# Graph layer: attention, routed experts, edge filter messages, and dense expert mixture

A Trainium2 kernel in raw Bass, and a series of changes to it. Each change is traced through the code, then its result is given.

The kernel runs one instruction stream per engine, and explicit semaphores order them: SP issues plain loads and stores, Pool the indirect gathers and scatters, the tensor engine matmuls and transposes, and the scalar and vector engines the elementwise work. It processes 3125 nodes as 25 tiles of 125 rows, with an attention stage, eight routed experts, an edge stage and eight dense experts. The edge stage takes 53125 edges in 85 chunks of five tiles: `gather` reads rows of `xn_d`, the engines form and sum messages, and `scatter` accumulates them into five copies of `agg_d`. Five folds then load these copies into `part`, add them on the vector engine and transpose the sum on the tensor engine. Most working buffers are doubled and indexed by `b`, and waits on counts computed from the loop index keep a buffer from being overwritten before its last reader.

## The inputs

The reference program's inputs, by name, type and shape:

~~~text
x: float32 [3125, 256]
src: int32 [53125]
dst: int32 [53125]
edge_attr_20: float32 [53125, 20]
L0_gnn_weight: float32 [256, 256]
L0_gnn_attn_l: float32 [4, 64]
L0_gnn_attn_r: float32 [4, 64]
L0_ffn_gate_w: float32 [256, 8]
L0_ffn_gate_b: float32 [8]
L0_ffn_w1: float32 [8, 256, 1024]
L0_ffn_b1: float32 [8, 1024]
L0_ffn_w2: float32 [8, 1024, 256]
L0_ffn_b2: float32 [8, 256]
L1_gnn_Wf1: float32 [20, 256]
L1_gnn_bf1: float32 [256]
L1_gnn_Wf2: float32 [256, 256]
L1_gnn_bf2: float32 [256]
L1_gnn_Wu1: float32 [256, 256]
L1_gnn_bu1: float32 [256]
L1_gnn_Wu2: float32 [256, 256]
L1_gnn_bu2: float32 [256]
L1_gnn_gamma: float32 [256]
L1_gnn_beta: float32 [256]
L1_ffn_Wr: float32 [256, 8]
L1_ffn_br: float32 [8]
L1_ffn_W1: float32 [8, 256, 256]
L1_ffn_b1: float32 [8, 256]
L1_ffn_g1: float32 [8, 256]
L1_ffn_be1: float32 [8, 256]
L1_ffn_m1: float32 [8, 256]
L1_ffn_v1: float32 [8, 256]
L1_ffn_W2: float32 [8, 256, 256]
L1_ffn_b2: float32 [8, 256]
L1_ffn_g2: float32 [8, 256]
L1_ffn_be2: float32 [8, 256]
L1_ffn_m2: float32 [8, 256]
L1_ffn_v2: float32 [8, 256]
L1_ffn_Wo: float32 [8, 256, 256]
L1_ffn_bo: float32 [8, 256]
~~~

## The kernel

This version passes the check below. Parts that the changes do not touch are left out, as marked.

~~~python
from contextlib import ExitStack
import numpy as np
import concourse.bass as bass
from concourse import mybir
F32 = mybir.dt.float32
I32 = mybir.dt.int32
ALU = mybir.AluOpType
ACT = mybir.ActivationFunctionType
AX_X = mybir.AxisListType.X
N_NODES, D = 3125, 256
P = 125
TILES = N_NODES // P
HALF = 128
KD = D // HALF
LN_EPS = 1e-5
HEADS, HEAD_D = 4, 64
TAB = D + 2 * HEADS
LEAK = 0.01
EXPERTS = 8
FF = 1024
FC = FF // HALF
CAP = 489
SLOTS = 512
ROW_TILES = SLOTS // HALF
LAST_ROWS = CAP - (ROW_TILES - 1) * HALF
DROPPED = 2 * EXPERTS * SLOTS
FLT_MAX = 3.4028234663852886e38
BIG = 10000.0
N_EDGES = 53125
N_RBF = 20
E_TILES = N_EDGES // P
GROUP = 5
CHUNKS = E_TILES // GROUP
CE = GROUP * P
CUT = 3 * P
PIECES = ((0, CUT), (CUT, CE))
AGG_ROWS = N_NODES + P
BN_EPS = 1e-5
FOLD = 5
FOLDS = TILES // FOLD
BN2_EPS = 1e-3
TOK = 4
STEPS = [(s, min(TOK, TILES - s)) for s in range(0, TILES, TOK)]
CHAN = ["bf1", "bu1", "bu2", "gamma", "beta"]
PAIR = ["b1", "g1", "be1", "m1", "v1", "b2", "g2", "be2", "m2", "v2"]
CH_AT = {n: KD * k for k, n in enumerate(CHAN)}
PAIR_AT = {n: KD * len(CHAN) + k * EXPERTS * KD for k, n in enumerate(PAIR)}
FFB1_AT = KD * len(CHAN) + len(PAIR) * EXPERTS * KD
N_CHAN = FFB1_AT + EXPERTS * FC
ROW_AT = {"attn_l": 0, "attn_r": D, "bf2": 2 * D, "b2": 3 * D,
          "gate_b": (3 + EXPERTS) * D, "br": (3 + EXPERTS) * D + EXPERTS}
N_ROW = (3 + EXPERTS) * D + 2 * EXPERTS
class Tally:
    def __init__(self, sem):
        self.sem, self.n = sem, 0
    def inc(self, instruction, by=1):
        self.n += by
        instruction.then_inc(self.sem, by)
        return self.n
def build(nc, A, out):
    with ExitStack() as ctx:
        def sb(name, shape, dt=F32):
            return ctx.enter_context(nc.sbuf_tensor(name, shape, dt))
        def sem(name):
            return ctx.enter_context(nc.semaphore(name))
        def dram(name, shape):
            return nc.dram_tensor(name, shape, F32).ap()
        bank = [ctx.enter_context(nc.psum_tensor(f"bank{i}", [128, 512], F32)) for i in range(8)]
# ... lines 69 to 117 left out
        def carve(at, parts, *shape):
            size = int(np.prod(shape))
            v = arena[0:parts, at:at + size]
            if len(shape) == 2:
                v = v.rearrange("p (a b) -> p a b", b=shape[1])
            elif len(shape) == 3:
                v = v.rearrange("p (a b c) -> p a b c", b=shape[1], c=shape[2])
            return v
# ... lines 126 to 195 left out
        y_gathered = sem("y_gathered")
        x2_ready = sem("x2_ready")
        xn_stored = sem("xn_stored")
        srow_in = [sem(f"srow_in{b}") for b in range(2)]
        attr_in = [sem(f"attr_in{b}") for b in range(2)]
        same_ready = sem("same_ready")
        sidx_ready = sem("sidx_ready")
        gidx_ready = sem("gidx_ready")
        e1_mm = sem("e1_mm")
        e1_silu = sem("e1_silu")
        e2_mm = sem("e2_mm")
        filt_ready = sem("filt_ready")
        msg_ready = sem("msg_ready")
        sum_mm = sem("sum_mm")
        sum_copied = sem("sum_copied")
        xg_in = [[sem(f"xg_in{b}_{t}") for t in range(GROUP)] for b in range(2)]
        added = [sem(f"added{t}") for t in range(GROUP)]
        edge_chain = sem("edge_chain")
        part_in = [sem(f"part_in{b}") for b in range(2)]
        agg_ready = sem("agg_ready")
        agg_turned = sem("agg_turned")
        agg_copied = sem("agg_copied")
        u_mm = sem("u_mm")
# ... lines 219 to 234 left out
        bo_added = sem("bo_added")
        aff_var = sem("aff_var")
        aff_std = sem("aff_std")
        aff_ready = sem("aff_ready")
        dw_in = [sem(f"dw_in{b}") for b in range(2)]
        d1_mm = sem("d1_mm")
        d1_act = sem("d1_act")
        d2_mm = sem("d2_mm")
        d2_act = sem("d2_act")
        d3_mm = sem("d3_mm")
        d3_added = sem("d3_added")
        stored = sem("stored")
        def ff1_bank(e, b, f):
            return bank[2 + (b * FC + f) % 4]
        block = ctx.enter_context(nc.Block())
        def waits(eng, constant, *needs):
            needs = [(s, v if isinstance(v, int) else eng.snap(v)) for s, v in needs]
            eng.wait_ge(*constant)
            for s, v in needs:
                eng.wait_ge(s, v)
        NS = len(STEPS)
        D3 = TILES
        @block.sync
        def _(sp):
            sp.dma_start(x[:], A["x"].rearrange("(p t) d -> p t d", t=TILES)).then_inc(x_in, 16)
            sp.dma_start(rows[:], A["rows"].partition_broadcast(HALF)).then_inc(vec_in, 16)
            sp.dma_start(waug[:, :, 0:D], A["gnn_w"].rearrange("(k p) d -> p k d", p=HALF)).then_inc(gnn_w_in, 16)
            sp.dma_start(chan[:], A["chan"]).then_inc(vec_in, 16)
            sp.dma_start(e0src[:], A["src"][0:N_NODES].rearrange("(p t) -> p t", t=TILES)).then_inc(idx_in, 16)
            sp.dma_start(e0dst[:], A["dst"][0:N_NODES].rearrange("(p t) -> p t", t=TILES)).then_inc(idx_in, 16)
            sp.dma_start(src_col[:], A["src_col"]).then_inc(idx_in, 16)
            sp.dma_start(dst_col[:], A["dst_col"]).then_inc(idx_in, 16)
            sp.dma_start(gate_w[:], A["gate_w"].rearrange("(k p) e -> p k e", p=HALF)).then_inc(small_w_in, 16)
# ... lines 268 to 277 left out
            for i, q in zq:
                lo, hi = q * 1024, min((q + 1) * 1024, AGG_ROWS)
                n = (hi - lo) // 128 if hi - lo == 1024 else 0
                if n:
                    sp.dma_start(agg_d[i][lo:hi, :].rearrange("(p r) d -> p (r d)", p=128),
                                 zeros[:]).then_inc(zero_filled, 16)
                else:
                    sp.dma_start(agg_d[i][lo:hi, :].rearrange("(p r) d -> p (r d)", r=2),
                                 zeros[0:(hi - lo) // 2, 0:2 * D]).then_inc(zero_filled, 16)
            sp.wait_ge(tab_copied, TILES)
            sp.dma_start(tab_d.rearrange("(p t) c -> p t c", t=TILES), tab[:]).then_inc(tab_stored, 16)
            sp.dma_start(al_d.rearrange("(p t) c -> p t c", t=TILES),
                         tab[:, :, D:D + HEADS]).then_inc(tab_stored, 16)
            def expert_loads(e, b, n, warm):
                if warm:
                    waits(sp, (scattered, 16 * TILES), (ff1_mm, (e - 1) * FC), (ff2_mm, (e - 1) * ROW_TILES))
                sp.dma_start(w1[b], A["w1"][bass.ds(e, 1)].rearrange("o (k p) f -> p (o k) f", p=HALF)).then_inc(ffw_in[b], 16)
                sp.dma_start(w2[b], A["w2"][bass.ds(e, 1)].rearrange("o (k p) f -> p (o k) f", p=HALF)).then_inc(ffw_in[b], 16)
            def expert_rows(e, b, warm):
                if warm:
                    sp.wait_ge(b_turned, (e - 1) * KD)
                sp.dma_start(brow[b], buf_d[bass.ds(e * SLOTS, SLOTS), :].rearrange("(j p) d -> p j d", p=128)).then_inc(brow_in[b], 16)
            def expert_store(e, b):
                sp.wait_ge(ff2_bias, (e + 1) * ROW_TILES)
                full = (ROW_TILES - 1) * HALF
                sp.dma_start(ybuf_d[bass.ds(e * CAP, full), :].rearrange("(j p) d -> p j d", p=128),
                             yrow[b][:, 0:ROW_TILES - 1, :]).then_inc(y_stored[b], 16)
                sp.dma_start(ybuf_d[bass.ds(e * CAP + full, LAST_ROWS), :],
                             yrow[b][0:LAST_ROWS, ROW_TILES - 1, :]).then_inc(y_stored[b], 16)
            sp.wait_ge(att_shift, 1)
            for b in range(2):
                expert_loads(b, b, 0, False)
            sp.wait_ge(scattered, 16 * TILES)
            sp.wait_ge(tab_gathered, 16 * 2 * TILES)
            for b in range(2):
                expert_rows(b, b, False)
            with sp.Fori(0, EXPERTS // 2 - 1) as i:
                for b in range(2):
                    expert_loads(i * 2 + 2 + b, b, 0, True)
                    expert_rows(i * 2 + 2 + b, b, True)
                    expert_store(i * 2 + b, b)
            for b in range(2):
                expert_store(EXPERTS - 2 + b, b)
            sp.wait_ge(ln_tile[2], TILES)
            sp.dma_start(xn_d.rearrange("(p t) d -> p t d", t=TILES), xn[:]).then_inc(xn_stored, 16)
            def edge_loads(c, b, warm):
                if warm:
                    sp.wait_ge(same_ready, c - 1)
                    sp.wait_ge(e1_mm, 4 * (c - 1))
                sp.dma_start(srow[b].rearrange("p g e -> p (g e)"),
                             A["src"][bass.ds(c * CE, CE)].partition_broadcast(P)).then_inc(srow_in[b], 16)
                sp.dma_start(attr[b], A["rbf_t"][:, bass.ds(c * CE, CE)]).then_inc(attr_in[b], 16)
            sp.wait_ge(x2_ready, FOLDS)
            for c in range(2):
                edge_loads(c, c, False)
            with sp.Fori(1, CHUNKS // 2) as i:
                for b in range(2):
                    edge_loads(i * 2 + b, b, True)
            edge_loads(CHUNKS - 1, 0, True)
            for i in range(GROUP):
                sp.wait_ge(added[i], 16 * CHUNKS)
            for f in range(FOLDS):
                if f >= 2:
                    sp.wait_ge(agg_turned, (f - 1) * FOLD)
                for i in range(GROUP):
                    src = agg_d[i][0:N_NODES, :].rearrange("(p t) d -> p t d", t=TILES)
                    sp.dma_start(part[f % 2][i], src[:, f * FOLD:(f + 1) * FOLD, :]).then_inc(part_in[f % 2], 16)
            def dense_loads(e, b, warm):
                if warm:
                    sp.wait_ge(d3_mm, (e - 1) * D3)
                for j, name in enumerate(("dw1", "dw2", "dwo")):
                    sp.dma_start(dw[b][:, j * KD:(j + 1) * KD, :],
                                 A[name][bass.ds(e, 1)].rearrange("o (k p) d -> p (o k) d", p=HALF)).then_inc(dw_in[b], 16)
            sp.wait_ge(h_ready, FOLDS * 2 * KD)
            for b in range(2):
                dense_loads(b, b, False)
            with sp.Fori(0, EXPERTS // 2 - 1) as i:
                for b in range(2):
                    dense_loads(i * 2 + 2 + b, b, True)
            sp.wait_ge(d3_added, EXPERTS * D3)
            sp.dma_start(out.rearrange("(p t) d -> p t d", t=TILES), x[:]).then_inc(stored, 16)
            sp.wait_ge(stored, 16)
        @block.gpsimd
        def _(pool):
# ... lines 362 to 389 left out
            for t in range(TILES):
                pool.indirect_dma_start(buf_d, bass.IndirectOffsetOnAxis(ap=slot_i[:, t:t + 1], axis=0), xn[:, t, :], None,
                                        bounds_check=EXPERTS * SLOTS - 1, oob_is_err=False).then_inc(scattered, 16)
            pool.wait_ge(slots_ready, 2)
            for b in range(2):
                pool.wait_ge(y_stored[b], EXPERTS // 2 * 32)
            for t in range(TILES):
                pool.indirect_dma_start(yg[:, t, :], None, ybuf_d, bass.IndirectOffsetOnAxis(ap=row_i[:, t:t + 1], axis=0)).then_inc(y_gathered, 16)
            def copy_gather_indices(c, b, warm):
                if warm:
                    for t in range(GROUP):
                        pool.wait_ge(xg_in[b][t], (c // 2) * 16 if isinstance(c, int) else (c - b) * 8)
                pool.tensor_copy(gidx[b][:], dst_col[:, bass.ds(c * GROUP, GROUP)]).then_inc(gidx_ready, 1)
            def gather(c, b, t, warm):
                waits(pool, (xn_stored, 16), (gidx_ready, c + 1), *([(msg_ready, (c - 2) * GROUP + t + 1)] if warm else []))
                pool.indirect_dma_start(xg[b][:, t, :], None, xn_d, bass.IndirectOffsetOnAxis(ap=gidx[b][:, t:t + 1], axis=0)).then_inc(xg_in[b][t], 16)
            def scatter(c, b, t, warm):
                waits(pool, (xn_stored, 16), (sidx_ready, c + 1), (sum_copied, c * GROUP + t + 1), *([(added[t], c * 16)] if warm else []))
                pool.indirect_dma_start(agg_d[t], bass.IndirectOffsetOnAxis(ap=sidx[b][:, t:t + 1], axis=0), summed[b][:, t, :], None,
                                        compute_op=ALU.add).then_inc(added[t], 16)
            def edge_chunk(c, b, last=False):
                if not last:
                    warm_next = not isinstance(c, int) or c >= 1
                    copy_gather_indices(c + 1, 1 - b, warm_next)
                for t in range(GROUP):
                    if not last:
                        gather(c + 1, 1 - b, t, warm_next)
                    scatter(c, b, t, not isinstance(c, int) or c >= 1)
            pool.wait_ge(x2_ready, FOLDS)
            copy_gather_indices(0, 0, False)
            for t in range(GROUP):
                gather(0, 0, t, False)
            for c in range(2):
                edge_chunk(c, c)
            with pool.Fori(1, CHUNKS // 2) as i:
                for b in range(2):
                    edge_chunk(i * 2 + b, b)
            edge_chunk(CHUNKS - 1, 0, last=True)
        @block.tensor
        def _(pe):
            pe.wait_ge(consts_ready, 4)
            def turn(k, t, src):
                pe.wait_ge(ln_tile[LN_OF[k]], t + 1)
                if t >= 2:
                    pe.wait_ge(turned_copied[k], t - 1)
                for j in range(KD):
                    ins = pe.transpose(bank[t % 2][:, j * P:(j + 1) * P], src[:, t, j * HALF:(j + 1) * HALF], ident[0:P, 0:P])
                ins.then_inc(turned[k], 1)
            LN_OF = (0, 1, 3)
            pe.wait_ge(waug_ready, 1)
            def table(t):
                pe.wait_ge(turned_copied[0], t + 1)
                if t >= 2:
                    pe.wait_ge(tab_copied, t - 1)
                for k in range(KD):
                    ins = pe.matmul(bank[2 + t % 2][0:P, 0:TAB], xT[:, k, t * P:(t + 1) * P], waug[:, k, :], start=k == 0, stop=k == KD - 1)
                ins.then_inc(tab_mm, 1)
# ... lines 447 to 451 left out
            def gate(k, t, w, done):
                pe.wait_ge(turned_copied[k], t + 1)
                for j in range(KD):
                    ins = pe.matmul(bank[4][0:P, t * EXPERTS:(t + 1) * EXPERTS], xT[:, j, t * P:(t + 1) * P], w[:, j, :], start=j == 0, stop=j == KD - 1)
                ins.then_inc(done, 1)
# ... lines 457 to 464 left out
            def expert(e, b, n):
                warm = not isinstance(e, int) or e >= 1
                pe.wait_ge(brow_in[b], n * 16)
                if warm:
                    pe.wait_ge(b_copied, e * KD)
                for k in range(KD):
                    for j in range(ROW_TILES):
                        ins = pe.transpose(bank[k][:, j * HALF:(j + 1) * HALF], brow[b][:, j, k * HALF:(k + 1) * HALF], ident[:])
                    ins.then_inc(b_turned, 1)
                pe.wait_ge(ffw_in[b], n * 32)
                pe.wait_ge(b_copied, (e + 1) * KD)
                for f in range(FC):
                    if warm or f >= 3:
                        pe.wait_ge(ff1_act, e * FC + f - 2)
                    for k in range(KD):
                        ins = pe.matmul(ff1_bank(e, b, f)[:, 0:CAP], w1[b][:, k, f * HALF:(f + 1) * HALF], bT[:, k, 0:CAP], start=k == 0, stop=k == KD - 1)
                    ins.then_inc(ff1_mm, 1)
                pe.wait_ge(ff1_act, (e + 1) * FC)
                for j in range(ROW_TILES):
                    m = HALF if j < ROW_TILES - 1 else LAST_ROWS
                    if warm or j >= 2:
                        pe.wait_ge(ff2_bias, e * ROW_TILES + j - 1)
                    for f in range(FC):
                        ins = pe.matmul(bank[6 + j % 2][0:m, 0:D], hid[b][:, f, j * HALF:j * HALF + m], w2[b][:, f, :], start=f == 0, stop=f == FC - 1)
                    ins.then_inc(ff2_mm, 1)
            for e in range(2):
                expert(e, e, 1)
# ... lines 492 to 494 left out
            def edge_first(c, b, n):
                pe.wait_ge(attr_in[b], n * 16)
                for a, (lo, hi) in enumerate(PIECES):
                    for k in range(KD):
                        if not isinstance(c, int) or c >= 1:
                            pe.wait_ge(e1_silu, (c - 1) * 4 + 2 * a + k + 1)
                        pe.matmul(bank[2 * a + k][:, 0:hi - lo], wf1[:, k * HALF:(k + 1) * HALF], attr[b][:, lo:hi],
                                  start=True, stop=True).then_inc(e1_mm, 1)
            def edge_filter(c, b, t):
                if t == 0:
                    pe.wait_ge(e1_silu, c * 4 + 2)
                if t == 3:
                    pe.wait_ge(e1_silu, c * 4 + 4)
                g = c * GROUP + t
                if not isinstance(c, int) or g >= 2:
                    pe.wait_ge(filt_ready, g - 1)
                for k in range(KD):
                    ins = pe.matmul(bank[4 + (b + t) % 2][0:P, 0:D], eh[b][:, k, t * P:(t + 1) * P], wf2[:, k, :], start=k == 0, stop=k == KD - 1)
                ins.then_inc(e2_mm, 1)
            def edge_sum(c, b, t):
                g = c * GROUP + t
                pe.wait_ge(msg_ready, g + 1)
                pe.wait_ge(same_ready, c + 1)
                if not isinstance(c, int) or g >= 2:
                    pe.wait_ge(sum_copied, g - 1)
                pe.matmul(bank[6 + (b + t) % 2][0:P, 0:D], same[b][:, t, :], msg[(b + t) % 2], start=True, stop=True).then_inc(sum_mm, 1)
            def edge_chunk(c, b, n_next, last=False):
                if not last:
                    edge_first(c + 1, 1 - b, n_next)
                for t in range(GROUP + 1):
                    if t < GROUP:
                        edge_filter(c, b, t)
                    if t >= 1:
                        edge_sum(c, b, t - 1)
            pe.wait_ge(ff2_bias, EXPERTS * ROW_TILES)
            edge_first(0, 0, 1)
            edge_chunk(0, 0, 1)
# ... lines 532 to 535 left out
            edge_chunk(CHUNKS - 1, 0, None, last=True)
            pe.wait_ge(sum_copied, E_TILES)
            def fold_turn(f):
                pe.wait_ge(agg_ready, f + 1)
                for q in range(FOLD):
                    g = f * FOLD + q
                    if g >= 2:
                        pe.wait_ge(agg_copied, g - 1)
                    for k in range(KD):
                        ins = pe.transpose(bank[g % 2][:, k * P:(k + 1) * P], part[f % 2][0][:, q, k * HALF:(k + 1) * HALF], ident[0:P, 0:P])
                    ins.then_inc(agg_turned, 1)
            def fold_layer(f, w, src, used, need, done, at):
                pe.wait_ge(used, need)
                for a, (lo, hi) in enumerate(PIECES):
                    for o in range(KD):
                        n = f * 4 + a * 2 + o
                        if n >= 2:
                            pe.wait_ge(u_silu if done is u_mm else h_ready, n - 1)
                        for k in range(KD):
                            ins = pe.matmul(bank[at + o][:, 0:hi - lo], w[:, k, o * HALF:(o + 1) * HALF], src[:, k, lo:hi], start=k == 0, stop=k == KD - 1)
                        ins.then_inc(done, 1)
# ... lines 557 to 562 left out
            for t in range(TILES):
                pe.wait_ge(bn_applied, KD * FOLDS if t >= TILES - 1 else KD * (t // FOLD + 1))
                if t >= 2:
                    pe.wait_ge(x3_ready, t - 1)
# ... lines 567 to 579 left out
            for t in range(TILES):
# ... lines 581 to 583 left out
                pe.matmul(bank[6 + t % 2][0:P, 0:D], mixT[:, t * P:(t + 1) * P], bo[:], start=True, stop=True).then_inc(bo_mm, 1)
            def dense_first(e, b, s, layer):
                at, n = STEPS[s]
                m = n * P
# ... lines 588 to 598 left out
            def dense_last(e, b, s):
                at, n = STEPS[s]
                pe.wait_ge(d2_act, e * (NS * KD) + s * KD + KD)
                for q in range(n):
                    g = e * D3 + at + q
                    if not isinstance(e, int) or e or at + q >= 2:
                        pe.wait_ge(d3_added, g - 1)
                    for k in range(KD):
                        ins = pe.matmul(bank[4 + (b + at + q) % 2][0:P, 0:D], h2[s % 2][:, k, q * P:(q + 1) * P], dw[b][:, 2 * KD + k, :], start=k == 0, stop=k == KD - 1)
                    ins.then_inc(d3_mm, 1)
            def dense_expert(e, b, n):
                pe.wait_ge(dw_in[b], n * 48)
                for s in range(NS + 2):
                    if s < NS:
                        dense_first(e, b, s, 0)
                    if 1 <= s <= NS:
                        dense_first(e, b, s - 1, 1)
                    if s >= 2:
                        dense_last(e, b, s - 2)
# ... lines 618 to 625 left out
        def _(act):
            def ln_sqrt(k):
                act.wait_ge(ln_var[k], 1)
                act.activation(rstd[:], mv[:, :, 1], ACT.Sqrt, bias=eps1[0:P, 0:1]).then_inc(ln_std[k], 1)
            def turn_copies(k):
                for t in range(TILES):
                    act.wait_ge(turned[k], t + 1)
                    act.activation(xT[:, :, t * P:(t + 1) * P], bank[t % 2][:, 0:KD * P].rearrange("p (k e) -> p k e", k=KD), ACT.Copy).then_inc(turned_copied[k], 1)
            act.wait_ge(consts_ready, 7)
            ln_sqrt(0)
            act.wait_ge(vec_in, 32)
            for j, v in enumerate(("v1", "v2")):
                ins = act.activation(scl[:, j, :], chan[:, PAIR_AT[v]:PAIR_AT[v] + EXPERTS * KD], ACT.Sqrt, bias=eps1[:, 1:2])
# ... lines 639 to 641 left out
            act.activation(sm8[:, 1, :, 0:HEADS], sm8[:, 0, :, 0:HEADS], ACT.Exp).then_inc(att_exp, 1)
            ln_sqrt(1)
            turn_copies(1)
            act.wait_ge(gate_shift, 1)
            act.activation(sm8[:, 2, :, :], sm8[:, 1, :, :], ACT.Exp).then_inc(gate_exp, 1)
            def expert(e, b, n):
                for k in range(KD):
                    act.wait_ge(b_turned, e * KD + k + 1)
                    if not isinstance(e, int) or e >= 1:
                        act.wait_ge(ff1_mm, e * FC)
                    act.activation(bT[:, k, :], bank[k][:], ACT.Copy).then_inc(b_copied, 1)
                for f in range(FC):
                    waits(act, (vec_in, 32), (ff1_mm, e * FC + f + 1), *([] if isinstance(e, int) and e < 2 else [(ff2_mm, (e - 1) * ROW_TILES)]))
                    act.activation(hid[b][:, f, 0:CAP], ff1_bank(e, b, f)[:, 0:CAP], ACT.Relu,
                                   bias=chan[:, bass.ds(e * FC + FFB1_AT + f, 1)]).then_inc(ff1_act, 1)
            for e in range(2):
                expert(e, e, 1)
            with act.Fori(1, EXPERTS // 2) as i:
                for b in range(2):
                    expert(i * 2 + b, b, i + 1)
            ln_sqrt(2)
            def edge_silu(c, b):
                for a, (lo, hi) in enumerate(PIECES):
                    for k in range(KD):
                        act.wait_ge(e1_mm, c * 4 + 2 * a + k + 1)
                        if not isinstance(c, int) or c >= 2:
                            act.wait_ge(e2_mm, (c - 1) * GROUP)
                        act.activation(eh[b][:, k, lo:hi], bank[2 * a + k][:, 0:hi - lo], ACT.Silu,
                                       bias=chan[:, CH_AT["bf1"] + k:CH_AT["bf1"] + k + 1]).then_inc(e1_silu, 1)
            def edge_chunk(c, b, last=False):
                if not last:
                    edge_silu(c + 1, 1 - b)
                for t in range(GROUP):
                    g = c * GROUP + t
                    act.wait_ge(sum_mm, g + 1)
                    if not isinstance(c, int) or c >= 2:
                        act.wait_ge(added[t], (c - 1) * 16)
                    act.activation(summed[b][:, t, :], bank[6 + (b + t) % 2][0:P, 0:D], ACT.Copy).then_inc(sum_copied, 1)
            act.wait_ge(x2_ready, FOLDS)
            edge_silu(0, 0)
            for c in range(2):
# ... lines 683 to 687 left out
            def fold_copies(f):
                for q in range(FOLD):
                    g = f * FOLD + q
                    act.wait_ge(agg_turned, g + 1)
                    if f >= 2:
                        act.wait_ge(u_mm, (f - 1) * 4)
# ... lines 694 to 701 left out
            def fold_bias(f):
                for a, (lo, hi) in enumerate(PIECES):
                    for o in range(KD):
                        act.wait_ge(h_mm, f * 4 + a * 2 + o + 1)
                        act.activation(xT[:, o, f * FOLD * P + lo:f * FOLD * P + hi], bank[4 + o][:, 0:hi - lo], ACT.Identity,
                                       bias=chan[:, CH_AT["bu2"] + o:CH_AT["bu2"] + o + 1]).then_inc(h_ready, 1)
            for f in range(FOLDS + 1):
                if f < FOLDS:
                    fold_copies(f)
                if f >= 1:
# ... lines 712 to 714 left out
            act.wait_ge(bn_scale, 1)
            for f in range(FOLDS):
                for k in range(KD):
                    act.activation(xT[:, k, f * FOLD * P:(f + 1) * FOLD * P], xT[:, k, f * FOLD * P:(f + 1) * FOLD * P], ACT.Identity,
                                   bias=csc[:, 2, k:k + 1], scale=csc[:, 1, k:k + 1]).then_inc(bn_applied, 1)
            ln_sqrt(3)
            turn_copies(2)
            act.wait_ge(mix_shift, 1)
            act.activation(sm8[:, 1, :, :], sm8[:, 0, :, :], ACT.Exp).then_inc(mix_exp, 1)
            for t in range(TILES):
                act.wait_ge(mix_turned, t + 1)
                act.activation(mixT[:, t * P:(t + 1) * P], bank[2 + t % 2][0:EXPERTS, 0:P], ACT.Copy).then_inc(mixT_ready, 1)
            act.wait_ge(aff_ready, 1)
            def dense_act(e, s, layer):
                at, n = STEPS[s]
                m = n * P
                mm, done, used = ((d1_mm, d1_act, d2_mm), (d2_mm, d2_act, d3_mm))[layer]
                g = e * (NS * KD) + s * KD
                dst = (h1, h2)[layer][s % 2]
                for o in range(KD):
                    if s >= 2:
                        back = [(used, (g - KD) if layer == 0 else e * D3 + STEPS[s - 2][0] + STEPS[s - 2][1])]
                    elif not isinstance(e, int) or e:
                        back = [(used, e * (NS * KD) if layer == 0 else e * D3)]
                    else:
                        back = []
                    waits(act, (aff_ready, 1), (mm, g + o + 1), *back)
                    act.activation(dst[:, o, 0:m], bank[2 * layer + o][:, 0:m], ACT.Relu,
                                   bias=shf[:, layer, bass.ds(e * KD + o, 1)], scale=scl[:, layer, bass.ds(e * KD + o, 1)]).then_inc(done, 1)
            def dense_expert(e):
                for s in range(NS + 1):
                    if s < NS:
                        dense_act(e, s, 0)
                    if s >= 1:
                        dense_act(e, s - 1, 1)
            for e in range(2):
                dense_expert(e)
            with act.Fori(1, EXPERTS // 2) as i:
                for b in range(2):
                    dense_expert(i * 2 + b)
        @block.vector
        def _(dve):
            chain = Tally(dve_chain)
            def step(ins):
                dve.wait_ge(chain.sem, chain.inc(ins))
            def layer_norm(k, ready):
                for t in range(TILES):
                    ready(t)
                    ins = dve.bn_stats(stats[:, t, :], x[:, t, :])
                step(ins)
                for t in range(TILES):
                    ins = dve.bn_aggr(mv[:, t, :], stats[:, t, :])
                ins.then_inc(ln_var[k], 1)
                dve.wait_ge(ln_std[k], 1)
                step(dve.reciprocal(rstd[:], rstd[:]))
                for t in range(TILES):
                    dve.tensor_scalar(xn[:, t, :], x[:, t, :], mv[:, t, 0:1], rstd[:, t:t + 1], ALU.subtract, ALU.mult).then_inc(ln_tile[k], 1)
            dve.wait_ge(vec_in, 32)
            dve.wait_ge(gnn_w_in, 16)
            for j, name in enumerate(("attn_l", "attn_r")):
# ... lines 775 to 787 left out
            def pair(name):
                return chan[:, PAIR_AT[name]:PAIR_AT[name] + EXPERTS * KD]
# ... lines 790 to 796 left out
            for j in range(2):
                ins = dve.tensor_tensor(shf[:, j, :], shf[:, j, :], pair(f"be{j + 1}"), ALU.add)
            ins.then_inc(aff_ready, 1)
            for t in range(TILES):
                dve.wait_ge(tab_mm, t + 1)
# ... lines 802 to 827 left out
            def bc(v, n):
                return v.rearrange("p (t o) -> p t o", o=1).to_broadcast([P, TILES, n])
            def rowbc(v):
                return v.rearrange("p (o e) -> p o e", o=1).to_broadcast([P, TILES, EXPERTS])
# ... lines 832 to 867 left out
            def expert(e, b, n):
                for j in range(ROW_TILES):
                    m = HALF if j < ROW_TILES - 1 else LAST_ROWS
                    dve.wait_ge(ff2_mm, e * ROW_TILES + j + 1)
                    if not isinstance(n, int):
                        dve.wait_ge(y_stored[b], n * 32)
                    dve.tensor_tensor(yrow[b][0:m, j, :], bank[6 + j % 2][0:m, 0:D], rows[0:m, bass.ds(e * D + ROW_AT["b2"], D)], ALU.add).then_inc(ff2_bias, 1)
            for e in range(2):
                expert(e, e, 0)
# ... lines 877 to 879 left out
            for f in range(FOLDS):
# ... lines 881 to 892 left out
                ins = dve.tensor_tensor(xf, xf, a, ALU.add)
                ins.then_inc(x2_ready, 1)
            dve.wait_ge(x2_ready, FOLDS)
            layer_norm(2, lambda t: None)
            dve.wait_ge(ln_tile[2], TILES)
# ... lines 898 to 901 left out
            def edge_chunk(c, b, n):
                warm = not isinstance(c, int) or c >= 2
                scol = src_col[:, bass.ds(c * GROUP, GROUP)]
                dve.wait_ge(srow_in[b], n * 16)
                if warm:
                    dve.wait_ge(sum_mm, (c - 1) * GROUP)
                dve.tensor_tensor(same[b], srow[b], scol.rearrange("p (g o) -> p g o", o=1).to_broadcast([P, GROUP, P]), ALU.is_equal).then_inc(same_ready, 1)
                dve.wait_ge(same_ready, c + 1)
                k = c * 6
                dve.tensor_tensor(earlier, same[b], before[:].rearrange("p (o e) -> p o e", o=1).to_broadcast([P, GROUP, P]), ALU.mult).then_inc(edge_chain, 1)
                dve.wait_ge(edge_chain, k + 1)
                dve.tensor_reduce(dup[:, 0, :], earlier, AX_X, ALU.add).then_inc(edge_chain, 1)
                dve.tensor_copy(srcf[:], scol).then_inc(edge_chain, 1)
                dve.wait_ge(edge_chain, k + 3)
                dve.tensor_scalar(dup[:, 1, :], srcf[:], -1.0, trash[:, 0:1], ALU.mult, ALU.add).then_inc(edge_chain, 1)
                dve.wait_ge(edge_chain, k + 4)
                dve.scalar_tensor_tensor(dup[:, 2, :], dup[:, 0, :], 0.5, dup[:, 1, :], ALU.is_gt, ALU.mult).then_inc(edge_chain, 1)
                dve.wait_ge(edge_chain, k + 5)
                dve.tensor_tensor(dup[:, 1, :], dup[:, 2, :], srcf[:], ALU.add).then_inc(edge_chain, 1)
                dve.wait_ge(edge_chain, k + 6)
                if warm:
                    for t in range(GROUP):
                        dve.wait_ge(added[t], (c - 1) * 16)
                dve.tensor_copy(sidx[b][:], dup[:, 1, :]).then_inc(sidx_ready, 1)
                for t in range(GROUP):
                    g = c * GROUP + t
                    q = (b + t) % 2
                    dve.wait_ge(e2_mm, g + 1)
                    dve.tensor_tensor(filt[q], bank[4 + q][0:P, 0:D], row["bf2"][0:P], ALU.add).then_inc(filt_ready, 1)
                    dve.wait_ge(filt_ready, g + 1)
                    dve.wait_ge(xg_in[b][t], n * 16)
                    if not isinstance(c, int) or g >= 2:
                        dve.wait_ge(sum_mm, g - 1)
                    dve.tensor_tensor(msg[q], filt[q], xg[b][:, t, :], ALU.mult).then_inc(msg_ready, 1)
            for c in range(2):
                edge_chunk(c, c, 1)
            with dve.Fori(1, CHUNKS // 2) as i:
                for b in range(2):
                    edge_chunk(i * 2 + b, b, i + 1)
            edge_chunk(CHUNKS - 1, 0, CHUNKS // 2 + 1)
            def stats_of(f):
                for a, (lo, hi) in enumerate(PIECES):
                    for o in range(KD):
                        dve.wait_ge(h_ready, f * 4 + a * 2 + o + 1)
                        ins = dve.bn_stats(cstat[:, o, 2 * f + a, :], xT[:, o, f * FOLD * P + lo:f * FOLD * P + hi])
                return ins
            for f in range(FOLDS):
                dve.wait_ge(part_in[f % 2], (f // 2 + 1) * GROUP * 16)
                p = part[f % 2]
                dve.tensor_tensor(p[1], p[1], p[2], ALU.add)
                step(dve.tensor_tensor(p[0], p[0], p[3], ALU.add))
                step(dve.tensor_tensor(p[1], p[1], p[4], ALU.add))
                dve.tensor_tensor(p[0], p[0], p[1], ALU.add).then_inc(agg_ready, 1)
                if f >= 2:
                    stats_of(f - 2)
            stats_of(FOLDS - 2)
            step(stats_of(FOLDS - 1))
            for k in range(KD):
                ins = dve.bn_aggr(cmv[:, k, :], cstat[:, k].rearrange("p a b -> p (a b)"))
            ins.then_inc(bn_var, 1)
            dve.wait_ge(bn_std, 1)
# ... lines 963 to 984 left out
            def dense_expert(e, b):
                for t in range(TILES):
                    dve.wait_ge(d3_mm, e * D3 + t + 1)
                    if not isinstance(e, int) or e:
                        dve.wait_ge(d3_added, (e - 1) * D3 + t + 1)
                    dve.scalar_tensor_tensor(x[:, t, :], bank[4 + (b + t) % 2][0:P, 0:D], mix[:, t, bass.ds(e, 1)], x[:, t, :],
                                             ALU.mult, ALU.add).then_inc(d3_added, 1)
# ... lines 992 to 999 left out
    def get(name):
        return np.asarray(inputs[name])
    def halves(name):
        return get(name).reshape(KD, HALF).T
    def pairs(name):
        return get("L1_ffn_" + name).reshape(EXPERTS, KD, HALF).transpose(2, 0, 1).reshape(HALF, EXPERTS * KD)
# ... lines 1006 to 1019 left out
def kernel(**inputs):
    import concourse.bacc as bacc
    from concourse.bass_utils import run_bass_kernel_spmd
    nc = bacc.Bacc("TRN2", target_bir_lowering=False, num_devices=1)
    arrays = _arrange(inputs)
    A = {k[3:]: nc.dram_tensor(k, v.shape, mybir.dt.from_np(v.dtype), kind="ExternalInput").ap() for k, v in arrays.items()}
    out = nc.dram_tensor("out_0", (N_NODES, D), F32, kind="ExternalOutput").ap()
    build(nc, A, out)
    r = run_bass_kernel_spmd(nc, [arrays], core_ids=[0])
    return r.results[0]["out_0"]
~~~

## The check

Each version is built for the chip and then run in the instruction-level simulator with its race detector on. The run must end, and the outputs must be finite and agree with the reference within bounds. A version can fail by a data race (a PSUM bank conflict among them), a semaphore race, a deadlock, NaN or inf, wrong values, a read of memory that it has not written, or a refusal by the build. The simulator fills memory that was never written with NaN and refuses most reads of bytes that still belong to an earlier tile.

## Change 1, to the kernel above

~~~diff
--- before.py
+++ after.py
@@ -415,7 +415,7 @@
                     if not last:
                         gather(c + 1, 1 - b, t, warm_next)
                     scatter(c, b, t, not isinstance(c, int) or c >= 1)
-            pool.wait_ge(x2_ready, FOLDS)
+            pool.wait_ge(xn_stored, 16)
             copy_gather_indices(0, 0, False)
             for t in range(GROUP):
                 gather(0, 0, t, False)
~~~

The change makes Pool wait for `xn_stored` at 16, in place of `x2_ready` at `FOLDS`, before the first `copy_gather_indices` and `gather`. Two things are to be checked: whether `xn_stored` at 16 can be reached only after every use of the memory of `gidx` and `xg` that `x2_ready` guarded, and whether the store that raises `xn_stored` needs nothing that Pool issues after this wait.

SP issues the store `sp.dma_start(xn_d.rearrange("(p t) d -> p t d", t=TILES), xn[:]).then_inc(xn_stored, 16)` behind `sp.wait_ge(ln_tile[2], TILES)`. The 25 counts of `ln_tile[2]` come from `layer_norm(2, lambda t: None)`, which the vector engine runs after `dve.wait_ge(x2_ready, FOLDS)`. So 16 on `xn_stored` follows five counts on `x2_ready`, and the new wait implies the old one. Every use that `x2_ready` ordered before the first writes of `gidx[0]` and `xg[0]` is still ordered. `gather` waits on `xn_stored` itself, so only the index copy moves later.

After the new wait Pool raises `gidx_ready`, `xg_in` and `added`. SP waits on `added` only after this store, and the vector engine waits on `xg_in` only in `edge_chunk`, after the normalisation. `ln_std[2]` comes from the scalar engine's `ln_sqrt(2)`, which stands before that engine's own edge phase. Pool issues the transfers that raise `scattered` and `y_gathered` before the new wait. The store therefore needs nothing from behind it, and no circle closes.

Verdict: it passes the check.

Result: the version passed the check.

## Change 2, to the kernel above

~~~diff
--- before.py
+++ after.py
@@ -651,7 +651,9 @@
                         act.wait_ge(ff1_mm, e * FC)
                     act.activation(bT[:, k, :], bank[k][:], ACT.Copy).then_inc(b_copied, 1)
                 for f in range(FC):
-                    waits(act, (vec_in, 32), (ff1_mm, e * FC + f + 1), *([] if isinstance(e, int) and e < 2 else [(ff2_mm, (e - 1) * ROW_TILES)]))
+                    act.wait_ge(ff1_mm, e * FC + f + 1)
+                    if not isinstance(e, int) or e >= 2:
+                        act.wait_ge(ff2_mm, (e - 1) * ROW_TILES)
                     act.activation(hid[b][:, f, 0:CAP], ff1_bank(e, b, f)[:, 0:CAP], ACT.Relu,
                                    bias=chan[:, bass.ds(e * FC + FFB1_AT + f, 1)]).then_inc(ff1_act, 1)
             for e in range(2):
@@ -732,13 +734,12 @@
                 g = e * (NS * KD) + s * KD
                 dst = (h1, h2)[layer][s % 2]
                 for o in range(KD):
+                    act.wait_ge(mm, g + o + 1)
                     if s >= 2:
-                        back = [(used, (g - KD) if layer == 0 else e * D3 + STEPS[s - 2][0] + STEPS[s - 2][1])]
+                        back = (g - KD) if layer == 0 else e * D3 + STEPS[s - 2][0] + STEPS[s - 2][1]
+                        act.wait_ge(used, back)
                     elif not isinstance(e, int) or e:
-                        back = [(used, e * (NS * KD) if layer == 0 else e * D3)]
-                    else:
-                        back = []
-                    waits(act, (aff_ready, 1), (mm, g + o + 1), *back)
+                        act.wait_ge(used, e * (NS * KD) if layer == 0 else e * D3)
                     act.activation(dst[:, o, 0:m], bank[2 * layer + o][:, 0:m], ACT.Relu,
                                    bias=shf[:, layer, bass.ds(e * KD + o, 1)], scale=scl[:, layer, bass.ds(e * KD + o, 1)]).then_inc(done, 1)
             def dense_expert(e):
~~~

The change replaces the two `waits` calls on the scalar engine with plain `wait_ge` calls, without the constant wait or `snap`. Two things are to be checked: whether consecutive waits on loop-computed counts (`ff1_mm` then `ff2_mm`, `mm` then `used`) each hold the activation to their own count, and whether the engine's earlier waits on `vec_in` and `aff_ready` cover every read of `chan`, `shf` and `scl`.

In `act.Fori` the expert number is `i * 2 + b`. Each `act.wait_ge` carries its own semaphore and its own expression of `i`, which is lowered to register operations, and `i` changes only at the back edge. The activation stands behind both waits in the engine's stream. At `e = 2` they ask `ff1_mm` for `17 + f` and `ff2_mm` for 4, the four row tiles of expert 0, last readers of `hid[0]`. In `dense_act`, `NS` is 7. For `s >= 2` layer 0 asks `d1_mm` for `14 * e + 2 * s + o + 1` and `d2_mm` for `14 * e + 2 * s - 2`, which covers the second layer of step `s - 2`, the last reader of `h1[s % 2]`. Both counts hold.

The loads of `rows` and `chan` raise `vec_in` by 16 each, and `act.wait_ge(vec_in, 32)` stands before the `scl` activations, ahead of every expert. `act.wait_ge(aff_ready, 1)` stands ahead of every dense activation. The dropped waits asked for the same 32 and 1 again, so every read of `chan`, `shf` and `scl` stays ordered.

Verdict: it passes the check.

Result: the version passed the check.

## Change 3, to the kernel above

This one passes the check and is taken as given; a later change starts from it.

~~~diff
--- before.py
+++ after.py
@@ -244,6 +244,9 @@
         d3_mm = sem("d3_mm")
         d3_added = sem("d3_added")
         stored = sem("stored")
+        sp_passed = sem("sp_passed")
+        pool_passed = sem("pool_passed")
+        act_passed = sem("act_passed")
         def ff1_bank(e, b, f):
             return bank[2 + (b * FC + f) % 4]
         block = ctx.enter_context(nc.Block())
~~~

## Change 4, on top of change 2

~~~diff
--- before.py
+++ after.py
@@ -247,11 +247,6 @@
         def ff1_bank(e, b, f):
             return bank[2 + (b * FC + f) % 4]
         block = ctx.enter_context(nc.Block())
-        def waits(eng, constant, *needs):
-            needs = [(s, v if isinstance(v, int) else eng.snap(v)) for s, v in needs]
-            eng.wait_ge(*constant)
-            for s, v in needs:
-                eng.wait_ge(s, v)
         NS = len(STEPS)
         D3 = TILES
         @block.sync
@@ -290,7 +285,8 @@
                          tab[:, :, D:D + HEADS]).then_inc(tab_stored, 16)
             def expert_loads(e, b, n, warm):
                 if warm:
-                    waits(sp, (scattered, 16 * TILES), (ff1_mm, (e - 1) * FC), (ff2_mm, (e - 1) * ROW_TILES))
+                    sp.wait_ge(ff1_mm, (e - 1) * FC)
+                    sp.wait_ge(ff2_mm, (e - 1) * ROW_TILES)
                 sp.dma_start(w1[b], A["w1"][bass.ds(e, 1)].rearrange("o (k p) f -> p (o k) f", p=HALF)).then_inc(ffw_in[b], 16)
                 sp.dma_start(w2[b], A["w2"][bass.ds(e, 1)].rearrange("o (k p) f -> p (o k) f", p=HALF)).then_inc(ffw_in[b], 16)
             def expert_rows(e, b, warm):
@@ -338,7 +334,7 @@
                 sp.wait_ge(added[i], 16 * CHUNKS)
             for f in range(FOLDS):
                 if f >= 2:
-                    sp.wait_ge(agg_turned, (f - 1) * FOLD)
+                    sp.wait_ge(agg_ready, f - 1)
                 for i in range(GROUP):
                     src = agg_d[i][0:N_NODES, :].rearrange("(p t) d -> p t d", t=TILES)
                     sp.dma_start(part[f % 2][i], src[:, f * FOLD:(f + 1) * FOLD, :]).then_inc(part_in[f % 2], 16)
@@ -401,10 +397,17 @@
                         pool.wait_ge(xg_in[b][t], (c // 2) * 16 if isinstance(c, int) else (c - b) * 8)
                 pool.tensor_copy(gidx[b][:], dst_col[:, bass.ds(c * GROUP, GROUP)]).then_inc(gidx_ready, 1)
             def gather(c, b, t, warm):
-                waits(pool, (xn_stored, 16), (gidx_ready, c + 1), *([(msg_ready, (c - 2) * GROUP + t + 1)] if warm else []))
+                pool.wait_ge(xn_stored, 16)
+                pool.wait_ge(gidx_ready, c + 1)
+                if warm:
+                    pool.wait_ge(msg_ready, (c - 2) * GROUP + t + 1)
                 pool.indirect_dma_start(xg[b][:, t, :], None, xn_d, bass.IndirectOffsetOnAxis(ap=gidx[b][:, t:t + 1], axis=0)).then_inc(xg_in[b][t], 16)
             def scatter(c, b, t, warm):
-                waits(pool, (xn_stored, 16), (sidx_ready, c + 1), (sum_copied, c * GROUP + t + 1), *([(added[t], c * 16)] if warm else []))
+                pool.wait_ge(xn_stored, 16)
+                pool.wait_ge(sidx_ready, c + 1)
+                pool.wait_ge(sum_copied, c * GROUP + t + 1)
+                if warm:
+                    pool.wait_ge(added[t], c * 16)
                 pool.indirect_dma_start(agg_d[t], bass.IndirectOffsetOnAxis(ap=sidx[b][:, t:t + 1], axis=0), summed[b][:, t, :], None,
                                         compute_op=ALU.add).then_inc(added[t], 16)
             def edge_chunk(c, b, last=False):
@@ -948,6 +951,8 @@
                 return ins
             for f in range(FOLDS):
                 dve.wait_ge(part_in[f % 2], (f // 2 + 1) * GROUP * 16)
+                if f >= 2:
+                    dve.wait_ge(agg_turned, (f - 1) * FOLD)
                 p = part[f % 2]
                 dve.tensor_tensor(p[1], p[1], p[2], ALU.add)
                 step(dve.tensor_tensor(p[0], p[0], p[3], ALU.add))
~~~

The change removes `waits` in favour of plain waits, makes the `part` loads wait on `agg_ready`, and moves the `agg_turned` wait to the vector engine. Two things are to be checked: whether `agg_ready` at `f - 1` means that the transposes of fold `f - 2` have finished reading `part[f % 2][0]`, and whether the consecutive plain waits in `expert_loads`, `gather` and `scatter` each enforce their loop-computed count.

`agg_ready` is raised once per fold by `dve.tensor_tensor(p[0], p[0], p[1], ALU.add).then_inc(agg_ready, 1)`. On the tensor engine `fold_turn` begins with `pe.wait_ge(agg_ready, f + 1)` and then reads `part[f % 2][0]` in ten transposes. At `f = 2` SP's `sp.wait_ge(agg_ready, f - 1)` asks for 1, and `fold_turn(0)` also asks for 1. One increment thus releases both SP's load of fold 2 into `part[0][0]` and the transposes of fold 0 out of it. The count says that the sum was written, not that it was read.

The new `agg_turned` wait of 5 stands before the vector engine's adds of fold 2. SP does not pass through it, so it does not hold back the loads of fold 2. The vector engine's wait for fold 0 asks `part_in[0]` for 80, its five loads, and says nothing of the sixth.

In `expert_loads`, `gather` and `scatter` each plain wait carries its own count, at `e = 2` 8 on `ff1_mm` and 4 on `ff2_mm`, and the index is fixed within an iteration. Those hold. The load into `part[0][0]` races with the transposes that read it.

Verdict: it fails with a data race.

Result: the version failed with a data race.

~~~text
RaceCondition: Single-core race (core 0)
READ(arena) without proper synchronization with prior op WRITE(arena) that updates part_in0 to 96, but this READ only waited on part_in0 >= 80. The prior op is SDMA packets on HWDGE queue of SP (qSPDynamicHW) engines 0,1,2,3,4 (#262 on engine 0).
Prior Instruction I-259 :  SP DMACopy wait:S[agg_ready]>=1 out=[dt.float32@arena_set:[[21504, 125], [1, 1280]]] in=[dt.float32@agg0_d_set+2560:[[6400, 125], [1, 1280]]] queue=qSPDynamicHW mode=Copy oob_is_err=True cce_op=AluOpType.bypass single_packet=False ant_dge_precooked=True  update:S[part_in0]+=16
[cut]
~~~

## Change 5, on top of change 3

~~~diff
--- before.py
+++ after.py
@@ -250,11 +250,10 @@
         def ff1_bank(e, b, f):
             return bank[2 + (b * FC + f) % 4]
         block = ctx.enter_context(nc.Block())
-        def waits(eng, constant, *needs):
-            needs = [(s, v if isinstance(v, int) else eng.snap(v)) for s, v in needs]
-            eng.wait_ge(*constant)
+        def waits(eng, passed, *needs):
             for s, v in needs:
                 eng.wait_ge(s, v)
+            eng.sem_inc(passed, 1)
         NS = len(STEPS)
         D3 = TILES
         @block.sync
@@ -293,15 +292,16 @@
                          tab[:, :, D:D + HEADS]).then_inc(tab_stored, 16)
             def expert_loads(e, b, n, warm):
                 if warm:
-                    waits(sp, (scattered, 16 * TILES), (ff1_mm, (e - 1) * FC), (ff2_mm, (e - 1) * ROW_TILES))
+                    waits(sp, sp_passed, (ff1_mm, (e - 1) * FC))
+                    waits(sp, sp_passed, (ff2_mm, (e - 1) * ROW_TILES))
                 sp.dma_start(w1[b], A["w1"][bass.ds(e, 1)].rearrange("o (k p) f -> p (o k) f", p=HALF)).then_inc(ffw_in[b], 16)
                 sp.dma_start(w2[b], A["w2"][bass.ds(e, 1)].rearrange("o (k p) f -> p (o k) f", p=HALF)).then_inc(ffw_in[b], 16)
             def expert_rows(e, b, warm):
                 if warm:
-                    sp.wait_ge(b_turned, (e - 1) * KD)
+                    waits(sp, sp_passed, (b_turned, (e - 1) * KD))
                 sp.dma_start(brow[b], buf_d[bass.ds(e * SLOTS, SLOTS), :].rearrange("(j p) d -> p j d", p=128)).then_inc(brow_in[b], 16)
             def expert_store(e, b):
-                sp.wait_ge(ff2_bias, (e + 1) * ROW_TILES)
+                waits(sp, sp_passed, (ff2_bias, (e + 1) * ROW_TILES))
                 full = (ROW_TILES - 1) * HALF
                 sp.dma_start(ybuf_d[bass.ds(e * CAP, full), :].rearrange("(j p) d -> p j d", p=128),
                              yrow[b][:, 0:ROW_TILES - 1, :]).then_inc(y_stored[b], 16)
@@ -325,8 +325,8 @@
             sp.dma_start(xn_d.rearrange("(p t) d -> p t d", t=TILES), xn[:]).then_inc(xn_stored, 16)
             def edge_loads(c, b, warm):
                 if warm:
-                    sp.wait_ge(same_ready, c - 1)
-                    sp.wait_ge(e1_mm, 4 * (c - 1))
+                    waits(sp, sp_passed, (same_ready, c - 1))
+                    waits(sp, sp_passed, (e1_mm, 4 * (c - 1)))
                 sp.dma_start(srow[b].rearrange("p g e -> p (g e)"),
                              A["src"][bass.ds(c * CE, CE)].partition_broadcast(P)).then_inc(srow_in[b], 16)
                 sp.dma_start(attr[b], A["rbf_t"][:, bass.ds(c * CE, CE)]).then_inc(attr_in[b], 16)
@@ -347,7 +347,7 @@
                     sp.dma_start(part[f % 2][i], src[:, f * FOLD:(f + 1) * FOLD, :]).then_inc(part_in[f % 2], 16)
             def dense_loads(e, b, warm):
                 if warm:
-                    sp.wait_ge(d3_mm, (e - 1) * D3)
+                    waits(sp, sp_passed, (d3_mm, (e - 1) * D3))
                 for j, name in enumerate(("dw1", "dw2", "dwo")):
                     sp.dma_start(dw[b][:, j * KD:(j + 1) * KD, :],
                                  A[name][bass.ds(e, 1)].rearrange("o (k p) d -> p (o k) d", p=HALF)).then_inc(dw_in[b], 16)
@@ -404,10 +404,10 @@
                         pool.wait_ge(xg_in[b][t], (c // 2) * 16 if isinstance(c, int) else (c - b) * 8)
                 pool.tensor_copy(gidx[b][:], dst_col[:, bass.ds(c * GROUP, GROUP)]).then_inc(gidx_ready, 1)
             def gather(c, b, t, warm):
-                waits(pool, (xn_stored, 16), (gidx_ready, c + 1), *([(msg_ready, (c - 2) * GROUP + t + 1)] if warm else []))
+                waits(pool, pool_passed, (gidx_ready, c + 1), *([(msg_ready, (c - 2) * GROUP + t + 1)] if warm else []))
                 pool.indirect_dma_start(xg[b][:, t, :], None, xn_d, bass.IndirectOffsetOnAxis(ap=gidx[b][:, t:t + 1], axis=0)).then_inc(xg_in[b][t], 16)
             def scatter(c, b, t, warm):
-                waits(pool, (xn_stored, 16), (sidx_ready, c + 1), (sum_copied, c * GROUP + t + 1), *([(added[t], c * 16)] if warm else []))
+                waits(pool, pool_passed, (sidx_ready, c + 1), (sum_copied, c * GROUP + t + 1), *([(added[t], c * 16)] if warm else []))
                 pool.indirect_dma_start(agg_d[t], bass.IndirectOffsetOnAxis(ap=sidx[b][:, t:t + 1], axis=0), summed[b][:, t, :], None,
                                         compute_op=ALU.add).then_inc(added[t], 16)
             def edge_chunk(c, b, last=False):
@@ -418,7 +418,7 @@
                     if not last:
                         gather(c + 1, 1 - b, t, warm_next)
                     scatter(c, b, t, not isinstance(c, int) or c >= 1)
-            pool.wait_ge(x2_ready, FOLDS)
+            pool.wait_ge(xn_stored, 16)
             copy_gather_indices(0, 0, False)
             for t in range(GROUP):
                 gather(0, 0, t, False)
@@ -654,7 +654,7 @@
                         act.wait_ge(ff1_mm, e * FC)
                     act.activation(bT[:, k, :], bank[k][:], ACT.Copy).then_inc(b_copied, 1)
                 for f in range(FC):
-                    waits(act, (vec_in, 32), (ff1_mm, e * FC + f + 1), *([] if isinstance(e, int) and e < 2 else [(ff2_mm, (e - 1) * ROW_TILES)]))
+                    waits(act, act_passed, (ff1_mm, e * FC + f + 1), *([] if isinstance(e, int) and e < 2 else [(ff2_mm, (e - 1) * ROW_TILES)]))
                     act.activation(hid[b][:, f, 0:CAP], ff1_bank(e, b, f)[:, 0:CAP], ACT.Relu,
                                    bias=chan[:, bass.ds(e * FC + FFB1_AT + f, 1)]).then_inc(ff1_act, 1)
             for e in range(2):
@@ -741,7 +741,7 @@
                         back = [(used, e * (NS * KD) if layer == 0 else e * D3)]
                     else:
                         back = []
-                    waits(act, (aff_ready, 1), (mm, g + o + 1), *back)
+                    waits(act, act_passed, (mm, g + o + 1), *back)
                     act.activation(dst[:, o, 0:m], bank[2 * layer + o][:, 0:m], ACT.Relu,
                                    bias=shf[:, layer, bass.ds(e * KD + o, 1)], scale=scl[:, layer, bass.ds(e * KD + o, 1)]).then_inc(done, 1)
             def dense_expert(e):
~~~

The change rewrites `waits` to increment a per-engine semaphore after its waits, drops the constant waits and `snap`, and starts Pool's edge phase on `xn_stored`. Two things are to be checked: whether calls with several loop-computed needs, in `gather`, `scatter` and the activations, enforce every count, and whether the single earlier waits on `xn_stored`, `scattered`, `vec_in` and `aff_ready` order all later accesses that relied on the repeated ones.

`waits` now runs `eng.wait_ge(s, v)` for each pair in `needs`, and only then `eng.sem_inc(passed, 1)`. For chunk 2, tile 0, `gather` asks `gidx_ready` for 3 and `msg_ready` for 1, and `scatter` asks `sidx_ready` for 3, `sum_copied` for 11 and `added[0]` for 32. Each is a separate wait on a constant or on an expression of the loop index, which changes only at the back edge, so all counts hold before the transfer. The activations have the same form. The `passed` counters are only raised: Pool's reaches 850 from 425 gathers and 425 scatters, below the 1360 that `added[t]` reaches.

`pool.wait_ge(xn_stored, 16)` stands before every gather and scatter in Pool's order. The Trainium skill's page "DMA: Bandwidth & Descriptors" says that the full 16 means all data landed. The store follows 25 counts of `ln_tile[2]`, hence `x2_ready` at 5, so the old start condition is met too. SP passes `scattered` at 400 before its warm loads. The scalar engine passes `vec_in` at 32 before its experts and `aff_ready` at 1 before `dense_act`. Every access stays ordered.

Verdict: it passes the check.

Result: the version passed the check.

## Change 6, on top of change 5

~~~diff
--- before.py
+++ after.py
@@ -418,7 +418,7 @@
                     if not last:
                         gather(c + 1, 1 - b, t, warm_next)
                     scatter(c, b, t, not isinstance(c, int) or c >= 1)
-            pool.wait_ge(xn_stored, 16)
+            pool.wait_ge(x2_ready, FOLDS)
             copy_gather_indices(0, 0, False)
             for t in range(GROUP):
                 gather(0, 0, t, False)
~~~

The change makes Pool wait for `x2_ready` at `FOLDS`, in place of `xn_stored` at 16, before its edge phase. Two things are to be checked: whether every `gather` is still ordered after the store that fills `xn_d`, given the waits left inside `gather`, and whether `x2_ready` at `FOLDS` suffices for the first writes to `gidx[0]` and `xg[0]` to follow all earlier uses of that memory.

In the version it starts from, `gather` has the call `waits(pool, pool_passed, (gidx_ready, c + 1), ...)`, with `msg_ready` added when warm and no `xn_stored`. Pool's single wait on that store was the line which now reads `pool.wait_ge(x2_ready, FOLDS)`. `x2_ready` reaches 5 before the vector engine starts `layer_norm(2, lambda t: None)`. That call takes statistics of 25 tiles, waits for the scalar engine's square root in `ln_std[2]`, and writes 25 tiles of `xn`. Only then does SP pass `sp.wait_ge(ln_tile[2], TILES)` and issue the store to `xn_d`.

Pool meanwhile runs `copy_gather_indices(0, 0, False)`, which raises `gidx_ready` to 1. `gather(0, 0, 0, False)` needs only that 1. It reads 125 rows of 256 values from `xn_d` before SP has issued the store, so every value it moves is unwritten memory, NaN in the simulator.

At the second place, the copy into `gidx[0]` stands behind `x2_ready` at 5. The first write of `xg[0]` is the faulty transfer itself, so its ordering against earlier users does not decide. NaN is read from `xn_d` as soon as the gather runs.

Verdict: it produces NaN or inf.

Result: the version produced NaN or inf.

~~~text
NonfiniteError: xn_d has 32000 nan elements, 100% of the runs that the gather moves
~~~

## Change 7, on top of change 2

~~~diff
--- before.py
+++ after.py
@@ -247,11 +247,6 @@
         def ff1_bank(e, b, f):
             return bank[2 + (b * FC + f) % 4]
         block = ctx.enter_context(nc.Block())
-        def waits(eng, constant, *needs):
-            needs = [(s, v if isinstance(v, int) else eng.snap(v)) for s, v in needs]
-            eng.wait_ge(*constant)
-            for s, v in needs:
-                eng.wait_ge(s, v)
         NS = len(STEPS)
         D3 = TILES
         @block.sync
@@ -290,7 +285,8 @@
                          tab[:, :, D:D + HEADS]).then_inc(tab_stored, 16)
             def expert_loads(e, b, n, warm):
                 if warm:
-                    waits(sp, (scattered, 16 * TILES), (ff1_mm, (e - 1) * FC), (ff2_mm, (e - 1) * ROW_TILES))
+                    sp.wait_ge(ff1_mm, (e - 1) * FC)
+                    sp.wait_ge(ff2_mm, (e - 1) * ROW_TILES)
                 sp.dma_start(w1[b], A["w1"][bass.ds(e, 1)].rearrange("o (k p) f -> p (o k) f", p=HALF)).then_inc(ffw_in[b], 16)
                 sp.dma_start(w2[b], A["w2"][bass.ds(e, 1)].rearrange("o (k p) f -> p (o k) f", p=HALF)).then_inc(ffw_in[b], 16)
             def expert_rows(e, b, warm):
@@ -401,10 +397,17 @@
                         pool.wait_ge(xg_in[b][t], (c // 2) * 16 if isinstance(c, int) else (c - b) * 8)
                 pool.tensor_copy(gidx[b][:], dst_col[:, bass.ds(c * GROUP, GROUP)]).then_inc(gidx_ready, 1)
             def gather(c, b, t, warm):
-                waits(pool, (xn_stored, 16), (gidx_ready, c + 1), *([(msg_ready, (c - 2) * GROUP + t + 1)] if warm else []))
+                pool.wait_ge(xn_stored, 16)
+                pool.wait_ge(gidx_ready, c + 1)
+                if warm:
+                    pool.wait_ge(msg_ready, (c - 2) * GROUP + t + 1)
                 pool.indirect_dma_start(xg[b][:, t, :], None, xn_d, bass.IndirectOffsetOnAxis(ap=gidx[b][:, t:t + 1], axis=0)).then_inc(xg_in[b][t], 16)
             def scatter(c, b, t, warm):
-                waits(pool, (xn_stored, 16), (sidx_ready, c + 1), (sum_copied, c * GROUP + t + 1), *([(added[t], c * 16)] if warm else []))
+                pool.wait_ge(xn_stored, 16)
+                pool.wait_ge(sidx_ready, c + 1)
+                pool.wait_ge(sum_copied, c * GROUP + t + 1)
+                if warm:
+                    pool.wait_ge(added[t], c * 16)
                 pool.indirect_dma_start(agg_d[t], bass.IndirectOffsetOnAxis(ap=sidx[b][:, t:t + 1], axis=0), summed[b][:, t, :], None,
                                         compute_op=ALU.add).then_inc(added[t], 16)
             def edge_chunk(c, b, last=False):
@@ -948,6 +951,8 @@
                 return ins
             for f in range(FOLDS):
                 dve.wait_ge(part_in[f % 2], (f // 2 + 1) * GROUP * 16)
+                if f >= 2:
+                    dve.wait_ge(agg_turned, (f - 1) * FOLD)
                 p = part[f % 2]
                 dve.tensor_tensor(p[1], p[1], p[2], ALU.add)
                 step(dve.tensor_tensor(p[0], p[0], p[3], ALU.add))
~~~

The change removes `waits`, uses plain waits in `expert_loads`, `gather` and `scatter`, and adds a vector-engine wait on `agg_turned` in the fold loop. Two things are to be checked: whether consecutive plain waits on loop-computed counts each hold the transfer behind them, and whether `agg_turned` can reach `(f - 1) * FOLD` without work that the vector engine issues only after that wait.

In `expert_loads` the two plain waits at `e = 2` ask `ff1_mm` for 8 and `ff2_mm` for 4, all matmuls of expert 0 on `w1[0]` and `w2[0]`. In `gather` at chunk 2, tile 0, they ask `gidx_ready` for 3 and `msg_ready` for 1. In `scatter` they ask `sidx_ready` for 3, `sum_copied` for 11 and `added[0]` for 32. Each call has its own semaphore and a constant or an expression of the loop index, which changes only at the back edge, and the transfer stands behind all of them. The dropped `scattered` wait repeats SP's earlier `sp.wait_ge(scattered, 16 * TILES)`.

At fold 2 the vector engine first waits for 160 on `part_in[0]`. That takes all ten loads of folds 0 and 2 in full, and SP issues the five of fold 2 only after `sp.wait_ge(agg_turned, (f - 1) * FOLD)`, which is 5. The new vector wait asks for the same 5. Folds 3 and 4 pair 10 and 15 in the same way, behind `part_in[1]` at 160 and `part_in[0]` at 240. Each new count is therefore reached before the wait on it begins, and it needs no later vector work.

Verdict: it passes the check.

Result: the version passed the check.
